# Transformer layer: attention, shared and routed experts, layer normalisations

A Trainium2 kernel in raw Bass, and a series of changes to it. Each change is traced through the code, then its result is given.

The kernel runs eight blocks of 512 rows through normalisation, sixteen attention heads, an output projection, a gate, a shared expert and 64 routed experts, and ends with a final normalisation. Each engine walks the same list of slots; `slot_work` issues the attention pieces of a slot, and `plan` adds background jobs such as weight splitting, the `x` chain and the post-attention chain. The weights of attention, the gate and the shared expert, and most activations, are held as a high and a low fp16 part, and a flag computed from the low weight bits chooses at run time whether the later projections issue the passes over the low weights. Buffers such as `QK`, `XT`, `PT` and the eight PSUM banks are reused, and explicit semaphore counts order each producer, reader and next writer. The last phase sums sixteen half-groups into the seven banks of `LB_`, takes statistics in `bP0` on the vector engine, and writes the normalised rows back into `fin`.

## The kernel

This version passes the check below. Parts that the changes do not touch are left out, as marked.

~~~python
from contextlib import ExitStack
import concourse.bass as bass
from concourse import mybir
F32 = mybir.dt.float32
F16 = mybir.dt.float16
U32 = mybir.dt.uint32
I32 = mybir.dt.int32
ALU = mybir.AluOpType
ACT = mybir.ActivationFunctionType
AX = mybir.AxisListType.X
NP = 8
NH = 16
NI = NP * NH
NU = 2 * NI
D = 256
E = 64
CAP = 96
NST = 8
SCALE = 128.0 ** -0.5
SX, SW, SV, SP_, SO = 4.0, 4.0, 2.0, 64.0, 128.0
SG, SA = 64.0, 64.0
GROUPS = (6, 7, 0, 1, 2, 3, 4, 5)
BATCH = ((0, 1), (2, 3, 4), (5, 6, 7), (8, 9, 10), (11, 12, 13), (14, 15))
MIXED = (13, 15)
PLAIN = [i for i in range(16) if i not in MIXED]
AHEAD = 4
POOL_LAST = ("s0 s1 s2 s3 s4 s5 s6 s7 x0 s8 x1 s9 x2 s10 x3 s11 x4 s12 x5 s13 x6 s14 x7 s15 "
             "x8 x9 x10 x11 x12 x14").split()
DVE_LAST = "b0 b1 b2 b3 b4 b5 v13 v15".split()
EPS = 1e-5
RSQRT_MAGIC = float(0x5F3759DF)
NOSIGN = 0x7FFF7FFF
FAR = 1.0e6
ROW = D + E + 1
NRING = 18
LATE = 6
INTO = {2: ("U", 18), 8: ("U", 19), 14: ("U", 20), 20: ("D", 6), 26: ("U", 21), 32: ("U", 22), 38: ("U",
        23), 44: ("D", 7)}
INTO.update({46 + 2 * g: ("W", g) for g in range(8)})
NB = 6
ORDER = {
# ... lines 42 to 53 left out
PAIRS = ("Q", "K", "V")
def lags(who, name):
    return [lag for part in ORDER[who] for n, lag in part if n == name]
FIRST = {n: max([1] + [(1 - lag) // 2 for who in ORDER for lag in lags(who, n)]) for n in PAIRS}
FIRST["V"] = max(FIRST["V"], 3)
FIRST.update({"O": 0})
WO_LAG = max(lags("pe", "WO"))
TAIL_AT = 2 * ((max(WO_LAG, max(lags("act", "O")), max(lags("dve", "O"))) - 3 + 1) // 2)
def pe_place(slot, name):
    return slot, [n for n, _ in ORDER["pe"][slot % 2]].index(name)
def slot_work(who, u, work):
    order, part = ORDER[who][u % 2], 0
    for j, (name, lag) in enumerate(order):
        w = u - lag
        if who in PLACE["x"]:
            work["at"](u, j)
        if name in FIRST:
            assert w % 2 == 0
            if FIRST[name] <= w // 2 < NI:
                work[name](w // 2)
        elif name == "bg":
            work[name](u, part, sum(n == "bg" for n, _ in order))
            part += 1
        elif 0 <= w < NU:
            work[name](w)
TURN_X = (11, 13)
PE_AT = (17, 19, 23, 31)
STORE_AT = (18, 20)
KEEP_AT = (22, 24)
PLACE = {
    "x": {
        "dve": ((1, 2), (1, 3), (1, 3), (1, 3), (2, 3), (2, 4), (3, 2), (3, 4), (4, 4), (4, 6), (4, 6), (5,
                1), (5, 2), (5, 2), (5, 4), (6, 1), (6, 1), (12, 0), (14, 0)),
# ... lines 87 to 103 left out
}
def places(chain, base):
    left = {who: iter(slots) for who, slots in PLACE[chain].items()}
    def at(who):
        slot, j = next(left[who])
        return base + slot, j
    return at
TAIL_ORDER = {
    'pe': ('U0 U1 U2 U3 c34 D0 c37 U4 c40 U5 U6 c73 U7 D1 U8 U9 U10 D2 U11 U12 U13 D3 U14 U15 U16 D4 U17 D5 '
            'c83'),
    'act': ('s0 c16 h0 s1 s2 c33 h1 h2 s3 c35 h3 y0 y1 c38 s4 c43 h4 s5 s6 h5 h6 s7 h7 y2 y3 s8 h8 s9 h9 s10 '
            'h10 y4 y5 s11 h11 s12 h12 s13 h13 y6 y7 s14 h14 s15 h15 s16 h16 y8 y9 s17 h17 y10 y11 c83'),
    'dve': ('c15 a0 c32 l0 a1 a2 l1 l2 a3 c36 l3 c42 a4 c58 l4 c72 a5 c75 a6 l5 l6 a7 l7 a8 l8 a9 l9 a10 l10 '
            'a11 l11 a12 l12 a13 l13 a14 l14 a15 l15 a16 l16 a17 l17 c83'),
}
def tail_work(who, chain, work):
    for name in TAIL_ORDER[who].split():
        if name[0] == "c":
            chain(int(name[1:]))
        else:
            work[name[0]](int(name[1:]))
REST = {(6, 11): 2, (6, 18): 5, (7, 8): 9, (7, 16): 12}
class Chain:
    def __init__(self, sem, plan):
        self.sem, self.plan, self.n = sem, plan, 0
        self.tail, self.tails = None, 0
    def step(self, engine, slot, fn, waits=(), alone=False):
        before = self.n
        self.n += 1
        if self.tail is not None and slot in (self.tail, self.tail + 101):
            slot = self.tail + self.tails
            self.tails += 1
        def run(eng):
            if not alone:
                eng.wait_ge(self.sem, before)
            for s, v in waits:
                eng.wait_ge(s, v)
            fn(eng).then_inc(self.sem, 1)
        self.plan[engine].setdefault(slot, []).append(run)
        return self.n
def build(nc, x, wc, wsc, wo_c, wo_s, bqkv, bo, gateT, sguT, sdT, ewT, ewd, out):
    ctx = ExitStack()
    with ctx:
        def sb(name, shape, dt=F32):
            return ctx.enter_context(nc.sbuf_tensor(name, shape, dt))
        def sem(name):
            return ctx.enter_context(nc.semaphore(name))
        bank = [ctx.enter_context(nc.psum_tensor(f"bank{i}", [128, 512], F32)) for i in range(8)]
        bS, bV, bO, bACC, bP0, bP1 = bank[0:2], bank[2], bank[3], bank[4:6], bank[6], bank[7]
        Hd = nc.dram_tensor("Hd", [4096, D], F32, kind="Internal").ap()
        Xd = nc.dram_tensor("Xd", [2048, D], F32, kind="Internal").ap()
        BUF = nc.dram_tensor("BUF", [CAP * E, ROW], F32, kind="Internal").ap()
        Y = [nc.dram_tensor(f"Y{i}", [4096, D], F32, kind="Internal").ap() for i in range(2)]
        X = sb("X", [128, 4, 4, D])
        W = sb("W", [128, 4, 2, 4096], F16)
        SCf = sb("SCf", [128, 1408])
        SSf = sb("SSf", [128, 1024])
        XN = sb("XN", [128, 4, D])
        RB = sb("RB", [128, 8192])
        RBh = RB[:, :].bitcast(F16)
        XT = RBh[:, 0:4096].rearrange("p (b l c n) -> p b l c n", b=2, l=2, c=2)
        QK = RB[:, 2048:4096].rearrange("p (b m n) -> p b m n", b=2, m=2)
        V = RBh[:, 8192:16384].rearrange("p (b l t n) -> p b l t n", b=2, l=2, t=4)
        P = sb("P", [128, 2, 512])
        PH = sb("PH", [128, 2, 2, 512], F16)
        PT = sb("PT", [128, 2, 2, 2, 2, 128], F16)
        O = sb("O", [128, 2, 512], F16)
        A = sb("A", [128, 4, D])
        RT = sb("RT", [128, 2, 4, ROW])
        HT = sb("HT", [128, NP, 2, 2, 512], F16)
        HTf = HT[:, :, :, :, :].rearrange("p g a b c -> p (g a b c)").bitcast(F32)
        stage = HTf.rearrange("p (k b n) -> p k b n", k=2, b=NST)
        SC_, SS_ = stage[:, 0, :, :], stage[:, 1, :, :]
# ... lines 177 to 195 left out
        ST = [st[:, k, :, :] for k in range(2)]
        MV = [mv[:, k, :, :] for k in range(2)]
        NW = [nw[:, k, :, :] for k in range(2)]
# ... lines 199 to 214 left out
        M = sb("M", [128, 4, E], F16)
        MC = sb("MC", [128, E], F16)
        Ms = sb("Ms", [128, E])
        L = sb("L", [128, E])
# ... lines 219 to 224 left out
        KP = Sx
# ... lines 226 to 230 left out
        def take(n, dt=F32):
            a = Wf[:, at[0]:at[0] + n]
            at[0] += n
            return a if dt == F32 else a.bitcast(dt)
# ... lines 235 to 243 left out
        BE = take(NB * ROW).rearrange("p (b n) -> p b n", b=NB)
        BT = take(2 * 192).rearrange("p (b n) -> p b n", b=2)
        sl2 = take(2 * 192).rearrange("p (b n) -> p b n", b=2)
        ac2 = take(2 * 192).rearrange("p (b j n) -> p b j n", b=2, j=2)
        OW = take(4 * 256).rearrange("p (b n) -> p b n", b=4)
        OUT95 = take(256)
        LB = take(ROW)
# ... lines 251 to 257 left out
        def flat(a, dims):
            return a.rearrange(dims).bitcast(F32)
        HW = [HTf[:, k * 1216:(k + 1) * 1216] for k in range(5)]
        WHOLE = {**{k: RB[:, k * 1216:(k + 1) * 1216] for k in range(6)}, 6: take(1216), 7: HW[0], 8: HW[1], 9: HW[2],
                 10: SCf[:, 0:1216], 15: RT[:, 0, :, :].rearrange("p t c -> p (t c)")[:, 0:1216], 16: HW[3], 17: HW[4]}
        EG = {b: a[:, 0:704] for b, a in WHOLE.items()}
        ED = {b: a[:, 704:1216] for b, a in WHOLE.items()}
# ... lines 265 to 271 left out
        YL = {g: HTf[:, g * 1024:(g + 1) * 1024].rearrange("p (t n) -> p t n", t=4) for g in range(LATE, NP)}
# ... lines 273 to 290 left out
        XC, PO, LC = Chain(s["xc"], plan), Chain(s["po"], plan), Chain(s["lc"], plan)
        PRO = -1
        END = NU + TAIL_AT + 3
# ... lines 294 to 296 left out
            def bn(t):
                return lambda eng: eng.bn_stats(ST[which][:, t, :], src(t))
            def bns(eng):
                for t in range(4):
                    r = bn(t)(eng)
                return r
            def ag(eng):
                for t in range(4):
                    r = eng.bn_aggr(MV[which][:, t, :], ST[which][:, t, :])
                return r
# ... lines 307 to 321 left out
        def normal(ch, which, at, dst, src, waits=()):
# ... lines 323 to 325 left out
            def one(t):
                return lambda eng: eng.activation(dst(t), src(t), ACT.Identity, bias=NW[which][:, 3, t:t + 1],
                                                  scale=NW[which][:, 1, t:t + 1])
            def four(eng):
                for t in range(4):
                    r = one(t)(eng)
                return r
            if at is whole or at is first:
                yield ch.step("act", at("act"), four, waits)
            else:
                for t in range(4):
                    yield ch.step("act", at("act"), one(t), () if t else waits, alone=t > 0)
        def whole(who):
            return END
        def first(who):
            return PRO
        def put(steps, *args):
            for n in steps(*args):
                pass
            return n
        p1_busy = {}
        def turn(ch, slot, at, src, c, dst, waits=(), wr=()):
            def pe(eng):
                for t in range(4):
                    r = eng.transpose(bP1[:, t * 128:(t + 1) * 128], src(t, c), ident[:, :])
                return r
            ch.step("pe", slot, pe, waits)
            ch.step("act", at("act"),
                    lambda e: e.activation(dst(0), bP1[:, :], ACT.Copy, scale=SX), wr)
            n = ch.step("dve", at("dve"),
                        lambda e: e.scalar_tensor_tensor(out=dst(1), in0=bP1[:, :], scalar=SX, in1=dst(0),
                                                         op0=ALU.mult, op1=ALU.subtract))
            p1_busy[slot] = (ch.sem, n)
        def k_place(i):
            return pe_place(2 * i + lags("pe", "K")[0], "K")
        def k_read(slot):
            return (s["kl"], sum(i < FIRST["K"] or k_place(i) < pe_place(slot, "bg") for i in range(NI)))
        def p1_read(i):
            if i < FIRST["K"]:
                return []
            before = [w for w in p1_busy if 0 <= w < END and pe_place(w, "bg") < k_place(i)]
            return [p1_busy[max(before)]] if before else []
        xt_ready = {}
        def x_jobs(bp):
            g = bp % 4
            base = (bp - 1) * 32
            def load(eng):
                if bp >= 4:
                    eng.wait_ge(s_x1[bp % 2], 32 * ((bp - 4) // 2 + 1))
                eng.dma_start(X[:, g, :, :], x[bp * 512:(bp + 1) * 512, :].rearrange("(t p) d -> p t d", p=128)
                              ).then_inc(s_x[g], 16)
            plan["sp"].setdefault(PRO if bp < 3 else base, []).append(load)
            at = places("x", base) if bp else first
            put(stats, XC, 0, at, lambda t: X[:, g, t, :], [(s_x[g], 16 * (bp // 4 + 1))])
            put(normal, XC, 0, at, lambda t: XN[:, t, :], lambda t: X[:, g, t, :])
            for c in range(2):
                slot = base + TURN_X[c] if bp else PRO
                w = [k_read(slot)] if bp else [(s["cg"], 2)]
                turn(XC, slot, at, lambda t, c: XN[:, t, c * 128:(c + 1) * 128], c,
                     lambda l, c=c: XT[:, bp % 2, l, c, :], w, [(s["k"], max(0, 16 * (bp - 1)))])
            xt_ready[bp] = XC.n
        wjobs = []
        for m, ch in [(0, 0), (1, 0), (2, 0), (2, 1), (3, 0), (0, 1), (1, 1), (2, 2), (3, 1),
                      (0, 2), (1, 2), (2, 3), (3, 2), (0, 3), (1, 3), (3, 3)]:
            wjobs += [(m, ch, 0), (m, ch, 1)]
        w_ready = {}
        def w_job(n):
            m, chn, c = wjobs[n]
            b = n % NST
            slot = PRO if n < 6 else {6: 0, 7: 1, 8: 1, 9: 2, 10: 3, 11: 3, 12: 4, 13: 4}.get(n, n - 10)
            def load(eng):
                if n >= NST:
                    eng.wait_ge(s["wl"], n - NST + 1)
                h = chn * 4 + c * 2
                for buf, q, o in ((SC_, wc, wo_c), (SS_, wsc, wo_s)):
                    if m < 3:
                        eng.dma_start(buf[:, b, :], q[m, c * 128:(c + 1) * 128, chn * 512:(chn + 1) * 512]
                                      ).then_inc(s_st[b], 16)
                    else:
                        eng.dma_start(buf[:, b, :].rearrange("p (h n) -> p h n", h=2),
                                      o[h * 128:(h + 2) * 128, :].rearrange("(h p) n -> p h n", p=128)
                                      ).then_inc(s_st[b], 16)
            cnt = 2 * (n // NST + 1)
            plan["sp"].setdefault(slot, []).append(load)
            if m < 3:
                o = c * 2048 + chn * 512
            else:
                o = (chn * 4 + c * 2) * 256
            hi, lo = W[:, m, 0, o:o + 512], W[:, m, 1, o:o + 512]
            def scaled(eng):
                eng.wait_ge(s_st[b], 16 * cnt)
                eng.tensor_tensor(SC_[:, b, :], SC_[:, b, :], SS_[:, b, :], ALU.mult).then_inc(s["wm"], 1)
            def high(eng):
                eng.wait_ge(s["wm"], n + 1)
                eng.activation(hi, SC_[:, b, :], ACT.Copy, scale=SW).then_inc(s["wh"], 1)
            def low(eng):
                eng.wait_ge(s["wh"], n + 1)
                eng.scalar_tensor_tensor(out=lo, in0=SC_[:, b, :], scalar=SW, in1=hi,
                                         op0=ALU.mult, op1=ALU.subtract).then_inc(s["wl"], 1)
                eng.wait_ge(s["wl"], n + 1)
                if n == 0:
                    eng.tensor_scalar(lowbits, lo.bitcast(U32), NOSIGN, None, ALU.bitwise_and).then_inc(s["lf"], 1)
                else:
                    eng.wait_ge(s["lf"], n)
                    eng.scalar_tensor_tensor(out=lowbits, in0=lo.bitcast(U32), scalar=NOSIGN, in1=lowbits,
                                             op0=ALU.bitwise_and, op1=ALU.bitwise_or).then_inc(s["lf"], 1)
            now = n < 14
            plan["pool"].setdefault(PRO if n < NST else slot, []).append(scaled)
            plan["act"].setdefault(slot if now else slot + 1, []).append(high)
            plan["dve"].setdefault(slot if now else slot + 2, []).append(low)
            w_ready[wjobs[n]] = n + 1
        def flag_jobs():
            def rows(eng):
                eng.wait_ge(s["lf"], 32)
                return eng.tensor_reduce(low1, lowbits, AX, ALU.max)
            LC.step("dve", 25, rows)
            LC.step("pe", 27, lambda e: e.transpose(bP1[0:1, 0:128], low1, ident[:, :]), [k_read(27)])
            n = LC.step("dve", 28, lambda e: e.tensor_reduce(low2, bP1[0:1, 0:128], AX, ALU.max))
            p1_busy[27] = (LC.sem, n)
            return LC.step("dve", 28, lambda e: e.tensor_scalar(low3, low2, 1.0, None, ALU.min))
        ht_ready, acc_free, a_free = {}, {}, {}
        def post_jobs(bp):
            g, base = bp % 4, (bp + 1) * 32
            rt = bp % 2
            last = bp + 1 == NP
            at = whole if last else places("p", base)
            def pe_at(k):
                return END if last else base + PE_AT[k]
# ... lines 454 to 473 left out
            n = put(normal, PO, 1, at, lambda t: RT[:, rt, t, 0:D], lambda t: X[:, g, t, :], w)
            def rows(d, h):
                o = bp * 512 + h * 256
                return d[o:o + 256, :].rearrange("(t p) d -> p t d", p=128)
            def store(eng, h, n=n):
                eng.wait_ge(s["po"], n)
                if bp and h == 0:
                    eng.wait_ge(s["hd"], 32 * bp)
                eng.dma_start(rows(Hd, h), RT[:, rt, 2 * h:2 * h + 2, 0:D]).then_inc(s["hd"], 16)
            def keep(eng, h, n=n):
                eng.wait_ge(s["po"], n)
                eng.dma_start(rows(Xd, h), X[:, g, 2 * h:2 * h + 2, :]).then_inc(s_x1[bp % 2], 16)
            for h in range(2):
                plan["sp"].setdefault(END + 100 if last else base + STORE_AT[h], []).append(
# ... lines 488 to 509 left out
            def gexp(eng):
                for t in range(4):
                    r = eng.activation(Sx[:, t, :], bP1[:, t * E:(t + 1) * E], ACT.Exp, bias=gm1[:, t:t + 1],
                                       scale=1.0 / (SX * SG), accum_out=gsum[:, t:t + 1])
                return r
# ... lines 515 to 521 left out
            def four(f):
                def run(eng):
                    for t in range(4):
                        r = f(eng, t)
                    return r
                return run
# ... lines 528 to 597 left out
        LOW_READY = flag_jobs()
# ... lines 599 to 602 left out
        A_FREE = a_free[NP - 1]
        LAST = END + 101
# ... lines 605 to 608 left out
        PO_END = PO.step("dve", LAST, lambda e: e.tensor_scalar(lix[:, :], lmax[:, :], -1.0, 0.0, ALU.add, ALU.max))
        def last_tokens(eng):
            eng.wait_ge(s["po"], PO_END)
            eng.wait_ge(s["hd"], 32 * NP)
            eng.indirect_dma_start(LB[0:E, 0:D], None, Hd, bass.IndirectOffsetOnAxis(ap=lix[:, 0:1], axis=0),
                                   bounds_check=4095, oob_is_err=False).then_inc(s["lb"], 16)
        plan["pool"].setdefault(END + 101, []).append(last_tokens)
        def last_rows(eng):
            eng.wait_ge(s["lb"], 16)
            eng.wait_ge(s["po"], PO_END)
            eng.wait_ge(s["bi"], 16 * 4)
            eng.dma_start(BUF[(CAP - 1) * E:CAP * E, :], LB[0:E, :]).then_inc(s["dd"], 16)
        plan["sp"].setdefault(END + 101, []).append(last_rows)
        LB_ = (bACC[0], bACC[1], bV, bO, bS[0], bS[1], bP1)
        NL = len(LB_)
        root = bP0[:, 0:64].rearrange("p (k t) -> p k t", k=2)
        MV_ = bP0[:, 128:192].rearrange("p (t n) -> p t n", n=2)
        def half(a, h):
            return a[:, 2 * h:2 * h + 2, :].rearrange("p t n -> p (t n)")
        def batch_of(i):
            return [i in b for b in BATCH].index(True)
        def place(i):
            return GROUPS[i // 2], i % 2
        def run_plan(who, eng, slot, k=0, n=1):
            fs = plan[who].get(slot, [])
            for f in fs[len(fs) * k // n:len(fs) * (k + 1) // n]:
                f(eng)
        SLOTS = range(0, END)
        def at_place(who, eng):
            return lambda u, j: [f(eng) for f in plan[who].get((u, j), [])]
        def chain_run(who, eng):
            done = [0]
            def run(n):
                for k in range(done[0], n):
                    run_plan(who, eng, END + k)
                done[0] = n
            return run
        GB = ((bS[0], bS[1]), (bV, bO))
        MT = (128, 128, 96)
        SHARED = [(sgh[:, 0, m, :, :], sgh[:, 1, m, :, :], sgf[:, m, :, :]) for m in range(2)] + [
            (sdh[:, 0, 0:2, :], sdh[:, 1, 0:2, :], sdf[:, 0:2, :]), (sdh[0:96, 0, 2, :], sdh[0:96, 1, 2, :], sdf[0:96, 2, :])]
        def up_bank(k):
            return GB[k % 2 if k < 3 * LATE else 1]
        block = ctx.enter_context(nc.Block())
        @block.sync
        def _(eng):
            eng.dma_start(bqk[:, :, :], bqkv).then_inc(s["cd"], 16)
            eng.dma_start(bo1[:, :], bo.rearrange("(a n) -> a n", a=1).broadcast_to([128, D])).then_inc(s["cd"], 16)
            eng.dma_start(gTf[:, :, :], gateT.rearrange("(c p) e -> p c e", p=128)).then_inc(s["gt"], 16)
            run_plan("sp", eng, PRO)
            def turn_p(w):
                eng.wait_ge(s["pl"], w + 1)
                if w >= 2:
                    eng.wait_ge(s["pv"], w - 1)
                eng.dma_start_transpose(PT[:, w % 2, :, :, :, :].rearrange("p l t c q -> p (l t c) q"),
                                        PH[:, w % 2, :, :].rearrange("p l n -> p (l n)")).then_inc(s_pt[w % 2], 16)
            work = {"T": turn_p, "bg": lambda *a: run_plan("sp", eng, *a)}
            for slot in SLOTS:
# ... lines 667 to 681 left out
                if 32 <= slot < 48 + 2 * (NP - LATE) and slot % 2 == 0:
# ... lines 683 to 686 left out
                    eng.dma_start(Y[1 if slot < 48 else 0][n * 512:(n + 1) * 512, :].rearrange("(k p) c -> p k c", p=128),
                                  zrow[:, 0:D].unsqueeze(1).broadcast_to([128, 4, D])).then_inc(s["yi"], 16)
            eng.wait_ge(s["wo"], NU)
            def expert_weights(e):
                b = e % NRING
# ... lines 692 to 706 left out
            for e in range(3, 7):
                eng.wait_ge(s["saf"], e - 1)
                expert_weights(e)
            eng.wait_ge(s["swl"], 4)
            eng.wait_ge(s["pl"], NU)
            eng.wait_ge(s["xc"], XC.n)
            for k in range(2):
                eng.wait_ge(s_pt[k], 16 * NI)
            eng.wait_ge(s["pv"], NU)
            eng.wait_ge(s["po"], A_FREE)
            for e in range(10, 15):
# ... lines 718 to 761 left out
            def c(ins, wait=False):
                ins.then_inc(s["cg"], 1)
                cg[0] += 1
                if wait:
                    eng.wait_ge(s["cg"], cg[0])
# ... lines 767 to 788 left out
            def p_low(w):
                eng.wait_ge(s["ph"], w + 1)
                eng.tensor_tensor(PH[:, w % 2, 1, :], P[:, w % 2, :], PH[:, w % 2, 0, :], ALU.subtract
                                  ).then_inc(s["pl"], 1)
# ... lines 793 to 826 left out
        def _(eng):
            PASS = ((0, 0), (0, 1), (1, 0))
            def passes(w, low):
                return [p for p in PASS if low or p[w] == 0]
            def proj_qk(i, m, low):
                bp, h = i // NH, i % NH
                bk_ = bP0 if m == 0 else bP1
                eng.wait_ge(s["xc"], xt_ready[bp])
                if bp == 0:
                    eng.wait_ge(s["wl"], w_ready[(m, h // 4, 1)])
                if m == 0:
                    eng.wait_ge(s["ql"], i)
                else:
                    eng.wait_ge(s["kl"], i)
                    for w in p1_read(i):
                        eng.wait_ge(*w)
                k, n = 0, 2 * len(passes(0, low))
                for c in range(2):
                    for a, b in passes(0, low):
                        r = eng.matmul(bk_[:, :], W[:, m, a, c * 2048 + h * 128:c * 2048 + (h + 1) * 128],
                                       XT[:, bp % 2, b, c, :], start=(k == 0), stop=(k == n - 1))
                        k += 1
                r.then_inc(s["q" if m == 0 else "k"], 1)
            def proj_v(j, low):
                g, t = j // 4, j % 4
                bp, hg = g // 4, g % 4
                eng.wait_ge(s["xc"], xt_ready[bp])
                if bp == 0:
                    eng.wait_ge(s["wl"], w_ready[(2, hg, 1)])
                eng.wait_ge(s["vl"], j)
                k, n = 0, 2 * len(passes(1, low))
                for c in range(2):
                    for a, b in passes(1, low):
                        r = eng.matmul(bV[:, :], XT[:, bp % 2, a, c, t * 128:(t + 1) * 128],
                                       W[:, 2, b, c * 2048 + hg * 512:c * 2048 + (hg + 1) * 512],
                                       start=(k == 0), stop=(k == n - 1))
                        k += 1
                r.then_inc(s["v"], 1)
            def scores(u):
                i, q = u // 2, u % 2
                if q == 0:
                    eng.wait_ge(s["ql"], i + 1)
                    eng.wait_ge(s["kl"], i + 1)
                if u >= 2:
# ... lines 871 to 875 left out
                r.then_inc(s["S"], 1)
            def pv(u):
                i, q = u // 2, u % 2
                h = i % NH
                if u % 8 == 0:
                    eng.wait_ge(s["vl"], 4 * (i // 4 + 1))
                eng.wait_ge(s_pt[u % 2], 16 * (u // 2 + 1))
                eng.wait_ge(s["ol"], i)
                k = 0
                for kc in range(2):
                    for a, b in PASS:
# ... lines 887 to 889 left out
                        k += 1
                r.then_inc(s["pv"], 1)
            def proj_o(u, low):
                i, q = u // 2, u % 2
                bp, h = i // NH, i % NH
                if bp == 0:
                    eng.wait_ge(s["wl"], w_ready[(3, h // 4, 1)])
                if h == 0 and bp:
                    eng.wait_ge(s["po"], acc_free[(bp - 1, q)])
                eng.wait_ge(s["ol"], i + 1)
                n = len(passes(1, low))
                for t in range(2):
                    for k, (a, b) in enumerate(passes(1, low)):
                        r = eng.matmul(bACC[q][:, t * 256:(t + 1) * 256], O[:, a, q * 256 + t * 128:q * 256 + (t + 1) * 128],
                                       W[:, 3, b, h * 256:(h + 1) * 256], start=(h == 0 and t == 0 and k == 0),
                                       stop=(h == NH - 1 and k == n - 1), skip_group_check=True)
                r.then_inc(s["wo"], 1)
            run_plan("pe", eng, PRO)
            for i in range(FIRST["Q"]):
                proj_qk(i, 0, True)
            for i in range(FIRST["K"]):
                proj_qk(i, 1, True)
            for j in range(FIRST["V"]):
                proj_v(j, True)
            def attention(slots, low):
                work = {"S": scores, "Q": lambda i: proj_qk(i, 0, low), "K": lambda i: proj_qk(i, 1, low),
                        "V": lambda j: proj_v(j, low), "WO": lambda w: proj_o(w, low), "PV": pv,
                        "bg": lambda *a: run_plan("pe", eng, *a)}
                for u in slots:
                    slot_work("pe", u, work)
            attention(range(0, 32), True)
            eng.wait_ge(s["lc"], LOW_READY)
            low = eng.value_load(low3[0:1, 0:1], min_val=0, max_val=1)
            with eng.If(low == 0):
                attention(range(32, END), False)
            with eng.Else():
                attention(range(32, END), True)
            def shared_up(k):
                g, j = divmod(k, 3)
                M_ = MT[j]
                if k == 0:
                    eng.wait_ge(s["swl"], 4)
                    eng.wait_ge(s["e"], NU)
                if k == 1:
                    eng.wait_ge(s["vl"], NI)
                    eng.wait_ge(s["ol"], NI)
                if k >= 2:
                    eng.wait_ge(s["saf"], k if k >= 3 * LATE else k - 1)
                if j == 0:
                    eng.wait_ge(s["po"], ht_ready[g])
                for m in range(2):
                    q = 0
                    for c in range(2):
                        for a, b in PASS:
                            r = eng.matmul(up_bank(k)[m][0:M_, :], sgh[:, a, m, c, j * 128:j * 128 + M_],
                                           HT[:, g, b, c, :], start=(q == 0), stop=(q == 5))
                            q += 1
                r.then_inc(s["sg"], 1)
            def shared_down(g):
                eng.wait_ge(s["sal"], 3 * (g + 1))
                for t in range(4):
                    if t % 2 == 0:
                        if g == 0:
                            eng.wait_ge(s["po"], acc_free[(NP - 1, t // 2)])
                        else:
                            eng.wait_ge(s["sy"], 2 * (g - 1) + t // 2 + 1)
                    q = 0
                    for j in range(3):
                        for a, b in PASS:
                            r = eng.matmul(bACC[t // 2][:, t % 2 * 256:(t % 2 + 1) * 256],
                                           ah[0:MT[j], g % 2, a, j, t * 128:(t + 1) * 128],
                                           sdh[0:MT[j], b, j, :], start=(q == 0), stop=(q == 8))
                            q += 1
                    r.then_inc(s["sdn"], 1)
            def w95_turn(g):
                if g == 0:
                    eng.wait_ge(s["sy"], 2 * NP)
                    eng.wait_ge(s["po"], PO_END)
                if g >= 2:
# ... lines 969 to 983 left out
            def e_up(e):
# ... lines 985 to 989 left out
                else:
                    eng.wait_ge(s["saf"], 3 * LATE)
                for m in range(2):
                    for j in range(2):
# ... lines 994 to 1010 left out
            for e in range(E + 2):
# ... lines 1012 to 1017 left out
                if e in INTO:
                    pe_piece[INTO[e][0]](INTO[e][1])
            eng.wait_ge(s["wtc"], NP)
            def last_part(i, part):
                g, h = place(i)
                if i >= NL and part != "sum" and (part == "yl" or g < LATE):
                    if i - NL in MIXED:
                        eng.wait_ge(s["fy"], MIXED.index(i - NL) + 1)
                    else:
                        eng.wait_ge(s["fn"], PLAIN.index(i - NL) + 1)
                if part == "sum":
                    eng.wait_ge(s["fa"], i + 1)
                for t in range(2):
                    n = 4 * g + 2 * h + t
                    lhs, rhs = {"yl": lambda: (ident[:, :], YL[g][:, 2 * h + t, :]),
                                "over": lambda: (W95T[:, n * 128:(n + 1) * 128], OUT95[0:E, :]),
                                "sum": lambda: (ident[:, :], fin[g][:, 0, 2 * h + t, :])}[part]()
                    r = eng.matmul(LB_[i % NL][:, t * 256:(t + 1) * 256], lhs, rhs,
                                   start=(t == 0 and (part == "yl" or part == "over" and g < LATE)),
                                   stop=(t == 1 and part == "sum"), skip_group_check=True)
                if part == "sum":
                    r.then_inc(s["fp"], 1)
            LATER = [i for i in range(2 * NP) if place(i)[0] >= LATE]
            for i in LATER:
                last_part(i, "yl")
            for k in range(4):
                eng.wait_ge(s_o95[k], 16 * E // 4)
            for i in range(AHEAD):
                last_part(i, "over")
            for i in range(2 * NP):
                last_part(i, "sum")
                if i + AHEAD < 2 * NP:
                    last_part(i + AHEAD, "over")
        @block.scalar
        def _(eng):
            def q_out(i):
                h = i % NH
                eng.wait_ge(s["q"], i + 1)
                if i >= 2:
                    eng.wait_ge(s["S"], 2 * i - 2)
                if i == 0:
                    eng.wait_ge(s["c0"], 2)
                eng.activation(QK[:, i % 2, 0, :], bP0[:, :], ACT.Identity, bias=bqk[:, 0, h:h + 1],
                               scale=SCALE / (SX * SW)).then_inc(s["ql"], 1)
            def v_high(j):
                eng.wait_ge(s["v"], j + 1)
                if j >= 8:
                    eng.wait_ge(s["pv"], 8 * (j // 4 - 1))
                eng.activation(V[:, j // 4 % 2, 0, j % 4, :], bV[:, :], ACT.Copy, scale=SV / (SX * SW)
                               ).then_inc(s["vh"], 1)
# ... lines 1068 to 1072 left out
            def o_high(i):
                h = i % NH
                eng.wait_ge(s["pv"], 2 * i + 2)
                if i >= 1:
                    eng.wait_ge(s["wo"], 2 * i)
# ... lines 1078 to 1088 left out
            def p_high(w):
                eng.wait_ge(s["pn"], w + 1)
                if w >= 2:
                    eng.wait_ge(s_pt[w % 2], 16 * (w // 2))
                eng.activation(PH[:, w % 2, 0, :], P[:, w % 2, :], ACT.Copy).then_inc(s["ph"], 1)
            work = {"O": o_high, "Q": q_out, "V": v_high,
                    "exp": exp, "P": p_high, "at": at_place("act", eng),
                    "bg": lambda *a: run_plan("act", eng, *a)}
            def shared_high(n):
                hi, f = SHARED[n][0], SHARED[n][2]
                if n == 0:
                    eng.wait_ge(s["sw"], 16 * 4)
                    eng.wait_ge(s["q"], NI)
                eng.activation(hi, f, ACT.Copy, scale=SG).then_inc(s["swh"], 1)
            for u in SLOTS:
                slot_work("act", u, work)
                if NU - 3 <= u <= NU:
                    shared_high(u - NU + 3)
            def act_silu(k):
                g, j = divmod(k, 3)
                eng.wait_ge(s["sg"], k + 1)
                if k >= 2:
                    eng.wait_ge(s["saf"], k - 1)
                eng.activation(sl[0:MT[j], k % 2, :], up_bank(k)[0][0:MT[j], :], ACT.Silu, scale=1.0 / (SX * SG)
                               ).then_inc(s["ssl"], 1)
# ... lines 1114 to 1119 left out
            def act_down(n):
                g, h = divmod(n, 2)
                eng.wait_ge(s["sdn"], 4 * g + 2 * h + 2)
                if 2 <= g < LATE:
                    eng.wait_ge(s_ys[g % 2], 16 * (g // 2))
                y = YL[g] if g >= LATE else yst[:, g % 2, :, :]
                eng.activation(y[:, 2 * h:2 * h + 2, :].rearrange("p t n -> p (t n)"), bACC[h][:, :],
                               ACT.Copy, scale=1.0 / (SA * SG)).then_inc(s["sy"], 1)
                if h and g < LATE:
                    eng.wait_ge(s["sy"], 2 * (g + 1))
                    eng.dma_start(Y[0][g * 512:(g + 1) * 512, :].rearrange("(t p) d -> p t d", p=128),
                                  yst[:, g % 2, :, :]).then_inc(s_ys[g % 2], 16)
            tail_work("act", chain_run("act", eng), {"s": act_silu, "h": act_high, "y": act_down})
            def w95_out(g):
                eng.wait_ge(s["wt"], g + 1)
                eng.activation(W95T[:, g * 512:(g + 1) * 512], bACC[g % 2][0:E, :], ACT.Copy).then_inc(s["wtc"], 1)
            def e_silu(e):
                eng.wait_ge(s["eg"], e + 1)
                if e >= 2:
                    eng.wait_ge(s["eac"], e - 1)
                eng.activation(sl2[0:88, e % 2, :], bS[e % 2][0:88, 0:192], ACT.Silu).then_inc(s["esl"], 1)
            def e_out(e):
                eng.wait_ge(s["eo"], e + 1)
# ... lines 1143 to 1157 left out
                        act_silu(n)
                    elif what == "D":
                        act_down(2 * n)
                        act_down(2 * n + 1)
                    else:
                        w95_out(n)
            for i in range(2 * NP):
                g, h = place(i)
                eng.wait_ge(s["fs"], batch_of(i) + 1)
                if i in MIXED:
                    if g < 4:
                        eng.wait_ge(s["xr"], 64)
                    else:
                        eng.wait_ge(s["po"], PO_END)
                for t in range(2):
                    c, k = 2 * i + t, 2 * h + t
                    if i in MIXED:
                        r = eng.activation(x1[g][:, k, :], x1[g][:, k, :], ACT.Identity, bias=fNW[:, 3, c:c + 1])
                    else:
                        r = eng.activation(fin[g][:, 0, k, :], LB_[i % NL][:, t * 256:(t + 1) * 256],
                                           ACT.Identity, bias=fNW[:, 3, c:c + 1], scale=fNW[:, 1, c:c + 1])
                r.then_inc(s["fb"] if i in MIXED else s["fn"], 1)
        @block.vector
        def _(eng):
            eng.wait_ge(s["cd"], 16 * 2)
            eng.tensor_scalar(bqk[:, 0, :], bqk[:, 0, :], SCALE, None, ALU.mult).then_inc(s["c0"], 1)
            eng.tensor_scalar(bqk[:, 2, :], bqk[:, 2, :], SO, None, ALU.mult).then_inc(s["c0"], 1)
            run_plan("dve", eng, PRO)
            def k_out(i):
# ... lines 1187 to 1192 left out
            def v_low(j):
                eng.wait_ge(s["vh"], j + 1)
                eng.scalar_tensor_tensor(out=V[:, j // 4 % 2, 1, j % 4, :], in0=bV[:, :], scalar=SV / (SX * SW),
                                         in1=V[:, j // 4 % 2, 0, j % 4, :], op0=ALU.mult, op1=ALU.subtract
                                         ).then_inc(s["vl"], 1)
            for i in range(FIRST["K"]):
                k_out(i)
            for j in range(FIRST["V"]):
                v_low(j)
            eng.wait_ge(s["gt"], 16)
            eng.tensor_scalar(gT[:, 0, :, :], gTf[:, :, :], SG, None, ALU.mult).then_inc(s["c0"], 1)
            eng.wait_ge(s["c0"], 3)
            eng.scalar_tensor_tensor(out=gT[:, 1, :, :], in0=gTf[:, :, :], scalar=SG, in1=gT[:, 0, :, :],
                                     op0=ALU.mult, op1=ALU.subtract).then_inc(s["c0"], 1)
            def recip(w):
                eng.wait_ge(s["e"], w + 1)
                eng.reciprocal(rr[:, w % 4, :], rs[:, w % 4, :]).then_inc(s["r"], 1)
            def row_max(u):
                eng.wait_ge(s["S"], u + 1)
                eng.tensor_reduce(nm0[:, u % 4, :], bS[u % 2][:, :].rearrange("p (t k) -> p t k", t=2), AX,
                                  ALU.max, negate=True).then_inc(s["mx"], 1)
            def o_low(i):
                h = i % NH
# ... lines 1216 to 1219 left out
            work = {"recip": recip, "max": row_max, "O": o_low,
                    "K": k_out, "V": v_low,
                    "at": at_place("dve", eng), "bg": lambda *a: run_plan("dve", eng, *a)}
            def shared_low(n):
                hi, lo, f = SHARED[n]
                eng.wait_ge(s["swh"], n + 1)
                eng.scalar_tensor_tensor(out=lo, in0=f, scalar=SG, in1=hi, op0=ALU.mult, op1=ALU.subtract
                                         ).then_inc(s["swl"], 1)
            for u in SLOTS:
                slot_work("dve", u, work)
                if NU - 2 <= u <= NU + 1:
                    shared_low(u - NU + 2)
            def dve_af(k):
                j = k % 3
                if k >= 2:
                    eng.wait_ge(s["sal"], k - 1)
                eng.wait_ge(s["ssl"], k + 1)
                eng.scalar_tensor_tensor(out=af[0:MT[j], k % 2, :], in0=up_bank(k)[1][0:MT[j], :],
                                         scalar=SA / (SX * SG), in1=sl[0:MT[j], k % 2, :],
                                         op0=ALU.mult, op1=ALU.mult).then_inc(s["saf"], 1)
            def dve_low(k):
                g, j = divmod(k, 3)
                eng.wait_ge(s["sah"], k + 1)
                eng.tensor_tensor(ah[0:MT[j], g % 2, 1, j, :], af[0:MT[j], k % 2, :],
                                  ah[0:MT[j], g % 2, 0, j, :], ALU.subtract).then_inc(s["sal"], 1)
            tail_work("dve", chain_run("dve", eng), {"a": dve_af, "l": dve_low})
            def e_rows(e):
                eng.wait_ge(s["et"], e + 1)
                if e >= 2:
                    eng.wait_ge(s["eg"], e - 1)
                eng.tensor_copy(BT[:, e % 2, :], bP0[:, 0:192]).then_inc(s["ebt"], 1)
                if e >= NB:
                    eng.wait_ge(s_ya[e % 2], 16 * ((e - NB) // 2 + 1))
# ... lines 1253 to 1269 left out
            def step(ins):
                ins.then_inc(s["fd"], 1)
                fd[0] += 1
                eng.wait_ge(s["fd"], fd[0])
            def last_stats(n):
# ... lines 1275 to 1291 left out
                eng.scalar_tensor_tensor(out=bias, in0=MV_[:, c0:c1, 0], scalar=-1.0, in1=y, op0=ALU.mult, op1=ALU.mult
                                         ).then_inc(s["fs"], 1)
            def last_mixed(i):
                g, h = place(i)
                eng.wait_ge(s["fb"], MIXED.index(i) + 1)
                for t in range(2):
                    c, k = 2 * i + t, 2 * h + t
# ... lines 1299 to 1304 left out
def kernel(**inputs):
# ... lines 1306 to 1329 left out
    args = [nc.dram_tensor(k, a.shape, _mybir.dt.from_np(a.dtype), kind="ExternalInput").ap()
            for k, a in arrays.items()]
    out = nc.dram_tensor("out_0", (4096, 256), _mybir.dt.float32, kind="ExternalOutput").ap()
# ... lines 1333 to 1336 left out
~~~

## The check

Each version is built for the chip and then run in the instruction-level simulator with its race detector on. The run must end, and the outputs must be finite and agree with the reference within bounds. A version can fail by a data race (a PSUM bank conflict among them), a semaphore race, a deadlock, NaN or inf, wrong values, a read of memory that it has not written, or a refusal by the build. The simulator fills memory that was never written with NaN and refuses most reads of bytes that still belong to an earlier tile.

## Change 1, to the kernel above

~~~diff
--- before.py
+++ after.py
@@ -16,6 +16,10 @@
 E = 64
 CAP = 96
 NST = 8
+W_AT = (0, 0, 1, 2, 2, 3, 4, 5, 5, 6, 7, 7, 8, 9, 10, 10, 11, 12, 12, 13, 14, 15, 15, 16)
+W_LEAD = (1, 1, 2)
+FLAG_AT = 19
+BRANCH_AT = 24
 SCALE = 128.0 ** -0.5
 SX, SW, SV, SP_, SO = 4.0, 4.0, 2.0, 64.0, 128.0
 SG, SA = 64.0, 64.0
@@ -24,6 +28,7 @@
 MIXED = (13, 15)
 PLAIN = [i for i in range(16) if i not in MIXED]
 AHEAD = 4
+REPEATS = 8
 POOL_LAST = ("s0 s1 s2 s3 s4 s5 s6 s7 x0 s8 x1 s9 x2 s10 x3 s11 x4 s12 x5 s13 x6 s14 x7 s15 "
              "x8 x9 x10 x11 x12 x14").split()
 DVE_LAST = "b0 b1 b2 b3 b4 b5 v13 v15".split()
@@ -77,6 +82,7 @@
         elif 0 <= w < NU:
             work[name](w)
 TURN_X = (11, 13)
+X_SHIFT = 12
 PE_AT = (17, 19, 23, 31)
 STORE_AT = (18, 20)
 KEEP_AT = (22, 24)
@@ -375,11 +381,12 @@
                 eng.dma_start(X[:, g, :, :], x[bp * 512:(bp + 1) * 512, :].rearrange("(t p) d -> p t d", p=128)
                               ).then_inc(s_x[g], 16)
             plan["sp"].setdefault(PRO if bp < 3 else base, []).append(load)
-            at = places("x", base) if bp else first
+            begin = base + (X_SHIFT if bp == 1 else 0)
+            at = places("x", begin) if bp else first
             put(stats, XC, 0, at, lambda t: X[:, g, t, :], [(s_x[g], 16 * (bp // 4 + 1))])
             put(normal, XC, 0, at, lambda t: XN[:, t, :], lambda t: X[:, g, t, :])
             for c in range(2):
-                slot = base + TURN_X[c] if bp else PRO
+                slot = begin + TURN_X[c] if bp else PRO
                 w = [k_read(slot)] if bp else [(s["cg"], 2)]
                 turn(XC, slot, at, lambda t, c: XN[:, t, c * 128:(c + 1) * 128], c,
                      lambda l, c=c: XT[:, bp % 2, l, c, :], w, [(s["k"], max(0, 16 * (bp - 1)))])
@@ -392,7 +399,7 @@
         def w_job(n):
             m, chn, c = wjobs[n]
             b = n % NST
-            slot = PRO if n < 6 else {6: 0, 7: 1, 8: 1, 9: 2, 10: 3, 11: 3, 12: 4, 13: 4}.get(n, n - 10)
+            slot = PRO if n < 6 else n - 6 if n < NST else W_AT[n - NST]
             def load(eng):
                 if n >= NST:
                     eng.wait_ge(s["wl"], n - NST + 1)
@@ -406,7 +413,7 @@
                                       o[h * 128:(h + 2) * 128, :].rearrange("(h p) n -> p h n", p=128)
                                       ).then_inc(s_st[b], 16)
             cnt = 2 * (n // NST + 1)
-            plan["sp"].setdefault(slot, []).append(load)
+            plan["sp"].setdefault(slot if n < NST else max(0, slot - W_LEAD[0]), []).append(load)
             if m < 3:
                 o = c * 2048 + chn * 512
             else:
@@ -429,20 +436,20 @@
                     eng.wait_ge(s["lf"], n)
                     eng.scalar_tensor_tensor(out=lowbits, in0=lo.bitcast(U32), scalar=NOSIGN, in1=lowbits,
                                              op0=ALU.bitwise_and, op1=ALU.bitwise_or).then_inc(s["lf"], 1)
-            now = n < 14
+            act_at, dve_at = (slot, slot) if n < NST else (slot + W_LEAD[1], slot + W_LEAD[2])
             plan["pool"].setdefault(PRO if n < NST else slot, []).append(scaled)
-            plan["act"].setdefault(slot if now else slot + 1, []).append(high)
-            plan["dve"].setdefault(slot if now else slot + 2, []).append(low)
+            plan["act"].setdefault(act_at, []).append(high)
+            plan["dve"].setdefault(dve_at, []).append(low)
             w_ready[wjobs[n]] = n + 1
         def flag_jobs():
             def rows(eng):
                 eng.wait_ge(s["lf"], 32)
                 return eng.tensor_reduce(low1, lowbits, AX, ALU.max)
-            LC.step("dve", 25, rows)
-            LC.step("pe", 27, lambda e: e.transpose(bP1[0:1, 0:128], low1, ident[:, :]), [k_read(27)])
-            n = LC.step("dve", 28, lambda e: e.tensor_reduce(low2, bP1[0:1, 0:128], AX, ALU.max))
-            p1_busy[27] = (LC.sem, n)
-            return LC.step("dve", 28, lambda e: e.tensor_scalar(low3, low2, 1.0, None, ALU.min))
+            LC.step("dve", FLAG_AT, rows)
+            LC.step("pe", FLAG_AT + 2, lambda e: e.transpose(bP1[0:1, 0:128], low1, ident[:, :]), [k_read(FLAG_AT + 2)])
+            n = LC.step("dve", FLAG_AT + 3, lambda e: e.tensor_reduce(low2, bP1[0:1, 0:128], AX, ALU.max))
+            p1_busy[FLAG_AT + 2] = (LC.sem, n)
+            return LC.step("dve", FLAG_AT + 3, lambda e: e.tensor_scalar(low3, low2, 1.0, None, ALU.min))
         ht_ready, acc_free, a_free = {}, {}, {}
         def post_jobs(bp):
             g, base = bp % 4, (bp + 1) * 32
@@ -921,9 +928,9 @@
             eng.wait_ge(s["lc"], LOW_READY)
             low = eng.value_load(low3[0:1, 0:1], min_val=0, max_val=1)
             with eng.If(low == 0):
-                attention(range(32, END), False)
+                attention(range(BRANCH_AT, END), False)
             with eng.Else():
-                attention(range(32, END), True)
+                attention(range(BRANCH_AT, END), True)
             def shared_up(k):
                 g, j = divmod(k, 3)
                 M_ = MT[j]
@@ -1042,11 +1049,13 @@
                 last_part(i, "yl")
             for k in range(4):
                 eng.wait_ge(s_o95[k], 16 * E // 4)
-            for i in range(AHEAD):
+            for i in range(NL):
                 last_part(i, "over")
+            for _ in range(REPEATS):
+                eng.matmul(bP0[:, 256:512], ident[:, :], YL[LATE][:, 0, :], start=True, stop=True)
             for i in range(2 * NP):
                 last_part(i, "sum")
-                if i + AHEAD < 2 * NP:
+                if NL <= i + AHEAD < 2 * NP:
                     last_part(i + AHEAD, "over")
         @block.scalar
         def _(eng):
~~~

The change moves the weight loads, the low-bits flag and the first slot of both branches on `low` to earlier slots, shifts the block-1 `x` chain, issues `NL` "over" parts up front and adds repeated matmuls into `bP0`. Two things are to be checked: whether the matmuls into `bP0[:, 256:512]` leave `root` and `MV_` intact, and whether the `attention` ranges on the tensor engine cover each slot exactly once.

`root` takes columns 0 to 63 of `bP0` and `MV_` columns 128 to 191, while the repeated matmuls write 256 to 511. All eight stand in front of `last_part(0, "sum")`. The Trainium skill's TensorE page has matmuls complete in program order, so every `fp` count comes after them. This place holds.

`attention(range(0, 32), True)` is unchanged, while both branches now begin at `BRANCH_AT`, 24, so slots 24 to 31 are issued twice. Take the first repeated `scores` with `q == 0`, index 2i. Its waits, `ql` and `kl` at i + 1 and `e` at 2i - 1, passed in the first run.

That run went on to index 2i + 6 or beyond, so `S` reaches 2i + 7. `QK` has two buffers, and by the rule in `q_out` an `S` of 2(i + 4) - 2 = 2i + 6 frees the buffer of i for i + 4. `k_out(i + 4)`, under the same rule, may by then write the K half that the repeated matmul reads. `scores` had asked for `kl` of i + 4, which covers `k_out` only up to i + 3. The vector engine's write and this read are unordered.

Verdict: it fails with a data race.

Result: the version failed with a data race.

~~~text
RaceCondition: Single-core race (core 0)
READ(RB) without proper synchronization with prior op WRITE(RB) which is DVE instruction #228, but this READ is only synchronized with DVE instructions through #224.
Prior Instruction I-26522 : DVE TensorScalarPtr wait:S[s_S]>=30 out=[dt.float32@RB_set+2560:[[8192, 128], [1, 512]]] in=[dt.float32@bank7_set:[[512, 128], [1, 512]], 0.0625, dt.float32@bqk_set+16:[[48, 128], [1, 1]]] op0=AluOpType.mult reverse0=False op1=AluOpType.add reverse1=False apply_transpose=False is_tensor_scalar_addr=False is_scalar_tensor_tensor=False is_tensor_tensor_scan=False negate_second_output=False  update:S[s_kl]++1
[cut]
~~~

## Change 2, to the kernel above

~~~diff
--- before.py
+++ after.py
@@ -1161,22 +1161,22 @@
                         act_down(2 * n + 1)
                     else:
                         w95_out(n)
-            for i in range(2 * NP):
-                g, h = place(i)
-                eng.wait_ge(s["fs"], batch_of(i) + 1)
-                if i in MIXED:
-                    if g < 4:
+            for h in range(2 * NP):
+                g = h // 2
+                eng.wait_ge(s["fs"], batch_of(g) + 1)
+                if h in MIXED:
+                    if h < 8:
                         eng.wait_ge(s["xr"], 64)
                     else:
                         eng.wait_ge(s["po"], PO_END)
                 for t in range(2):
-                    c, k = 2 * i + t, 2 * h + t
-                    if i in MIXED:
+                    c, k = 2 * h + t, h % 2 * 2 + t
+                    if h in MIXED:
                         r = eng.activation(x1[g][:, k, :], x1[g][:, k, :], ACT.Identity, bias=fNW[:, 3, c:c + 1])
                     else:
-                        r = eng.activation(fin[g][:, 0, k, :], LB_[i % NL][:, t * 256:(t + 1) * 256],
+                        r = eng.activation(fin[g][:, 0, k, :], LB_[h % 7][:, t * 256:(t + 1) * 256],
                                            ACT.Identity, bias=fNW[:, 3, c:c + 1], scale=fNW[:, 1, c:c + 1])
-                r.then_inc(s["fb"] if i in MIXED else s["fn"], 1)
+                r.then_inc(s["fb"] if h in MIXED else s["fn"], 1)
         @block.vector
         def _(eng):
             eng.wait_ge(s["cd"], 16 * 2)
~~~

The change rewrites the scalar engine's final loop to run over `h`, deriving `g` as `h // 2` and the rest of its indices and waits from `h` and `g`. Two things are to be checked: whether `g` selects the `fin` and `x1` group that `place` assigns to the same step, and whether the wait on `fs` covers the batch that writes the `fNW` columns being read.

`GROUPS` is `(6, 7, 0, 1, 2, 3, 4, 5)`, so `place(0)` is group 6, while `h // 2` at h = 0 is group 0. The first activation therefore writes `fin[0][:, 0, 0, :]`. By `place(4)` the tensor engine's "sum" part 4 reads those elements, after `fa >= 5`. Group 0 lies below `LATE`, so `act_down` sent its rows to `Y[0]` in DRAM, and a DMA has to bring them back into `fin[0]`.

The only wait that the loop puts in front of the write is `fs` of `batch_of(0) + 1`, which is 1. `BATCH[0]` is `(0, 1)`; both steps belong to group 6, and their sums need `fa` of 1 and 2. A count of 1 in `fs` says nothing about the load into `fin[0]`, so the scalar engine and that load write the same bytes unordered.

The `fNW` wait is wrong as well: h = 2 reads columns 4 and 5 of `BATCH[1]` but waits for `batch_of(1) + 1`, again 1. That fault begins at h = 2, after the write at h = 0.

Verdict: it fails with a data race.

Result: the version failed with a data race.

~~~text
RaceCondition: Single-core race (core 0)
WRITE(RB) without proper synchronization with prior op WRITE(RB) that updates s_fl0 to 16, but this WRITE only waited on s_fl0 >= 0. The prior op is SDMA packets on HWDGE queue of SP (qSPDynamicHW) engines 0,1,2,3,4,5,6,7,8,9,10,11,12,13,14,15 (#638 on engine 0).
Prior Instruction I-1541 :  SP DMACopy out=[dt.float32@RB_set:[[8192, 128], [256, 4], [1, 256]]] in=[dt.float32@Y0_set:[[256, 128], [32768, 4], [1, 256]]] queue=qSPDynamicHW mode=Copy oob_is_err=True cce_op=AluOpType.bypass single_packet=False ant_dge_precooked=True  update:S[s_fl0]+=16
[cut]
~~~

## Change 3, to the kernel above

This one passes the check and is taken as given; a later change starts from it.

~~~diff
--- before.py
+++ after.py
@@ -16,6 +16,10 @@
 E = 64
 CAP = 96
 NST = 8
+W_AT = (0, 0, 1, 2, 2, 3, 4, 5, 5, 6, 7, 7, 8, 9, 10, 10, 11, 12, 12, 13, 14, 15, 15, 16)
+W_LEAD = (1, 1, 2)
+FLAG_AT = 19
+BRANCH_AT = 24
 SCALE = 128.0 ** -0.5
 SX, SW, SV, SP_, SO = 4.0, 4.0, 2.0, 64.0, 128.0
 SG, SA = 64.0, 64.0
@@ -24,6 +28,7 @@
 MIXED = (13, 15)
 PLAIN = [i for i in range(16) if i not in MIXED]
 AHEAD = 4
+REPEATS = 8
 POOL_LAST = ("s0 s1 s2 s3 s4 s5 s6 s7 x0 s8 x1 s9 x2 s10 x3 s11 x4 s12 x5 s13 x6 s14 x7 s15 "
              "x8 x9 x10 x11 x12 x14").split()
 DVE_LAST = "b0 b1 b2 b3 b4 b5 v13 v15".split()
@@ -77,6 +82,7 @@
         elif 0 <= w < NU:
             work[name](w)
 TURN_X = (11, 13)
+X_SHIFT = 12
 PE_AT = (17, 19, 23, 31)
 STORE_AT = (18, 20)
 KEEP_AT = (22, 24)
@@ -375,11 +381,12 @@
                 eng.dma_start(X[:, g, :, :], x[bp * 512:(bp + 1) * 512, :].rearrange("(t p) d -> p t d", p=128)
                               ).then_inc(s_x[g], 16)
             plan["sp"].setdefault(PRO if bp < 3 else base, []).append(load)
-            at = places("x", base) if bp else first
+            begin = base + (X_SHIFT if bp == 1 else 0)
+            at = places("x", begin) if bp else first
             put(stats, XC, 0, at, lambda t: X[:, g, t, :], [(s_x[g], 16 * (bp // 4 + 1))])
             put(normal, XC, 0, at, lambda t: XN[:, t, :], lambda t: X[:, g, t, :])
             for c in range(2):
-                slot = base + TURN_X[c] if bp else PRO
+                slot = begin + TURN_X[c] if bp else PRO
                 w = [k_read(slot)] if bp else [(s["cg"], 2)]
                 turn(XC, slot, at, lambda t, c: XN[:, t, c * 128:(c + 1) * 128], c,
                      lambda l, c=c: XT[:, bp % 2, l, c, :], w, [(s["k"], max(0, 16 * (bp - 1)))])
@@ -392,7 +399,7 @@
         def w_job(n):
             m, chn, c = wjobs[n]
             b = n % NST
-            slot = PRO if n < 6 else {6: 0, 7: 1, 8: 1, 9: 2, 10: 3, 11: 3, 12: 4, 13: 4}.get(n, n - 10)
+            slot = PRO if n < 6 else n - 6 if n < NST else W_AT[n - NST]
             def load(eng):
                 if n >= NST:
                     eng.wait_ge(s["wl"], n - NST + 1)
@@ -406,7 +413,7 @@
                                       o[h * 128:(h + 2) * 128, :].rearrange("(h p) n -> p h n", p=128)
                                       ).then_inc(s_st[b], 16)
             cnt = 2 * (n // NST + 1)
-            plan["sp"].setdefault(slot, []).append(load)
+            plan["sp"].setdefault(slot if n < NST else max(0, slot - W_LEAD[0]), []).append(load)
             if m < 3:
                 o = c * 2048 + chn * 512
             else:
@@ -429,20 +436,20 @@
                     eng.wait_ge(s["lf"], n)
                     eng.scalar_tensor_tensor(out=lowbits, in0=lo.bitcast(U32), scalar=NOSIGN, in1=lowbits,
                                              op0=ALU.bitwise_and, op1=ALU.bitwise_or).then_inc(s["lf"], 1)
-            now = n < 14
+            act_at, dve_at = (slot, slot) if n < NST else (slot + W_LEAD[1], slot + W_LEAD[2])
             plan["pool"].setdefault(PRO if n < NST else slot, []).append(scaled)
-            plan["act"].setdefault(slot if now else slot + 1, []).append(high)
-            plan["dve"].setdefault(slot if now else slot + 2, []).append(low)
+            plan["act"].setdefault(act_at, []).append(high)
+            plan["dve"].setdefault(dve_at, []).append(low)
             w_ready[wjobs[n]] = n + 1
         def flag_jobs():
             def rows(eng):
                 eng.wait_ge(s["lf"], 32)
                 return eng.tensor_reduce(low1, lowbits, AX, ALU.max)
-            LC.step("dve", 25, rows)
-            LC.step("pe", 27, lambda e: e.transpose(bP1[0:1, 0:128], low1, ident[:, :]), [k_read(27)])
-            n = LC.step("dve", 28, lambda e: e.tensor_reduce(low2, bP1[0:1, 0:128], AX, ALU.max))
-            p1_busy[27] = (LC.sem, n)
-            return LC.step("dve", 28, lambda e: e.tensor_scalar(low3, low2, 1.0, None, ALU.min))
+            LC.step("dve", FLAG_AT, rows)
+            LC.step("pe", FLAG_AT + 2, lambda e: e.transpose(bP1[0:1, 0:128], low1, ident[:, :]), [k_read(FLAG_AT + 2)])
+            n = LC.step("dve", FLAG_AT + 3, lambda e: e.tensor_reduce(low2, bP1[0:1, 0:128], AX, ALU.max))
+            p1_busy[FLAG_AT + 2] = (LC.sem, n)
+            return LC.step("dve", FLAG_AT + 3, lambda e: e.tensor_scalar(low3, low2, 1.0, None, ALU.min))
         ht_ready, acc_free, a_free = {}, {}, {}
         def post_jobs(bp):
             g, base = bp % 4, (bp + 1) * 32
@@ -917,13 +924,13 @@
                         "bg": lambda *a: run_plan("pe", eng, *a)}
                 for u in slots:
                     slot_work("pe", u, work)
-            attention(range(0, 32), True)
+            attention(range(0, BRANCH_AT), True)
             eng.wait_ge(s["lc"], LOW_READY)
             low = eng.value_load(low3[0:1, 0:1], min_val=0, max_val=1)
             with eng.If(low == 0):
-                attention(range(32, END), False)
+                attention(range(BRANCH_AT, END), False)
             with eng.Else():
-                attention(range(32, END), True)
+                attention(range(BRANCH_AT, END), True)
             def shared_up(k):
                 g, j = divmod(k, 3)
                 M_ = MT[j]
@@ -1042,11 +1049,13 @@
                 last_part(i, "yl")
             for k in range(4):
                 eng.wait_ge(s_o95[k], 16 * E // 4)
-            for i in range(AHEAD):
+            for i in range(NL):
                 last_part(i, "over")
+            for _ in range(REPEATS):
+                eng.matmul(bP0[:, 256:512], ident[:, :], YL[LATE][:, 0, :], start=True, stop=True)
             for i in range(2 * NP):
                 last_part(i, "sum")
-                if i + AHEAD < 2 * NP:
+                if NL <= i + AHEAD < 2 * NP:
                     last_part(i + AHEAD, "over")
         @block.scalar
         def _(eng):
~~~

## Change 4, on top of change 3

This one passes the check and is taken as given; later changes start from it.

~~~diff
--- before.py
+++ after.py
@@ -24,14 +24,14 @@
 SX, SW, SV, SP_, SO = 4.0, 4.0, 2.0, 64.0, 128.0
 SG, SA = 64.0, 64.0
 GROUPS = (6, 7, 0, 1, 2, 3, 4, 5)
-BATCH = ((0, 1), (2, 3, 4), (5, 6, 7), (8, 9, 10), (11, 12, 13), (14, 15))
-MIXED = (13, 15)
+BATCH = ((0, 1), (2, 3), (4, 5, 6), (7, 8, 9), (10, 11, 12), (13, 14, 15))
+MIXED = (9, 11, 13, 15)
 PLAIN = [i for i in range(16) if i not in MIXED]
-AHEAD = 4
+AHEAD = 2
 REPEATS = 8
-POOL_LAST = ("s0 s1 s2 s3 s4 s5 s6 s7 x0 s8 x1 s9 x2 s10 x3 s11 x4 s12 x5 s13 x6 s14 x7 s15 "
-             "x8 x9 x10 x11 x12 x14").split()
-DVE_LAST = "b0 b1 b2 b3 b4 b5 v13 v15".split()
+POOL_LAST = ("s0 s1 s2 s3 s4 s5 s6 s7 s8 s9 s10 x0 s11 x1 s12 x2 s13 x3 s14 x4 s15 x5 x6 x7 "
+             "x8 x10 x12 x14").split()
+DVE_LAST = "b0 b1 b2 b3 b4 v9 b5 v11 v13 v15".split()
 EPS = 1e-5
 RSQRT_MAGIC = float(0x5F3759DF)
 NOSIGN = 0x7FFF7FFF
@@ -115,12 +115,11 @@
         return base + slot, j
     return at
 TAIL_ORDER = {
-    'pe': ('U0 U1 U2 U3 c34 D0 c37 U4 c40 U5 U6 c73 U7 D1 U8 U9 U10 D2 U11 U12 U13 D3 U14 U15 U16 D4 U17 D5 '
-            'c83'),
-    'act': ('s0 c16 h0 s1 s2 c33 h1 h2 s3 c35 h3 y0 y1 c38 s4 c43 h4 s5 s6 h5 h6 s7 h7 y2 y3 s8 h8 s9 h9 s10 '
-            'h10 y4 y5 s11 h11 s12 h12 s13 h13 y6 y7 s14 h14 s15 h15 s16 h16 y8 y9 s17 h17 y10 y11 c83'),
-    'dve': ('c15 a0 c32 l0 a1 a2 l1 l2 a3 c36 l3 c42 a4 c58 l4 c72 a5 c75 a6 l5 l6 a7 l7 a8 l8 a9 l9 a10 l10 '
-            'a11 l11 a12 l12 a13 l13 a14 l14 a15 l15 a16 l16 a17 l17 c83'),
+    'pe': ('U2 U3 c34 U4 c37 U5 c40 D0 U6 U7 c59 U8 U9 D1 U10 U11 U12 D2 U13 U14 U15 D3 c73 U16 U17 D4 D5 c83'),
+    'dve': ('c17 a0 c19 l0 c22 a1 c32 l1 a2 c36 a3 c39 l2 l3 c42 a4 c53 a5 c56 l4 c58 a6 l5 c60 a7 c61 l6 c63 l7 c65 '
+            'a8 a9 l8 c67 l9 a10 c69 l10 a11 c71 l11 a12 a13 l12 c72 a14 c74 l13 l14 c75 a15 l15 a16 a17 l16 l17 c83'),
+    'act': ('c16 s0 h0 s1 h1 s2 c35 s3 h2 h3 c43 s4 s5 h4 h5 s6 y0 h6 s7 s8 h7 y1 s9 h8 h9 s10 y2 s11 h10 s12 y3 h11 '
+            's13 h12 y4 s14 s15 h13 y5 h14 y6 y7 s16 h15 h16 s17 h17 y8 y9 y10 y11 c83'),
 }
 def tail_work(who, chain, work):
     for name in TAIL_ORDER[who].split():
@@ -128,6 +127,8 @@
             chain(int(name[1:]))
         else:
             work[name[0]](int(name[1:]))
+EARLY = (256, 258)
+SPLIT_AT = (253, 253, 255, 256)
 REST = {(6, 11): 2, (6, 18): 5, (7, 8): 9, (7, 16): 12}
 class Chain:
     def __init__(self, sem, plan):
@@ -650,12 +651,12 @@
                     run_plan(who, eng, END + k)
                 done[0] = n
             return run
-        GB = ((bS[0], bS[1]), (bV, bO))
+        GB = ((bV, bP0), (bS[0], bS[1]), (bV, bO))
         MT = (128, 128, 96)
         SHARED = [(sgh[:, 0, m, :, :], sgh[:, 1, m, :, :], sgf[:, m, :, :]) for m in range(2)] + [
             (sdh[:, 0, 0:2, :], sdh[:, 1, 0:2, :], sdf[:, 0:2, :]), (sdh[0:96, 0, 2, :], sdh[0:96, 1, 2, :], sdf[0:96, 2, :])]
         def up_bank(k):
-            return GB[k % 2 if k < 3 * LATE else 1]
+            return GB[k % 2 if k < 3 * LATE else 2]
         block = ctx.enter_context(nc.Block())
         @block.sync
         def _(eng):
@@ -918,27 +919,16 @@
                 proj_qk(i, 1, True)
             for j in range(FIRST["V"]):
                 proj_v(j, True)
-            def attention(slots, low):
-                work = {"S": scores, "Q": lambda i: proj_qk(i, 0, low), "K": lambda i: proj_qk(i, 1, low),
-                        "V": lambda j: proj_v(j, low), "WO": lambda w: proj_o(w, low), "PV": pv,
-                        "bg": lambda *a: run_plan("pe", eng, *a)}
-                for u in slots:
-                    slot_work("pe", u, work)
-            attention(range(0, BRANCH_AT), True)
-            eng.wait_ge(s["lc"], LOW_READY)
-            low = eng.value_load(low3[0:1, 0:1], min_val=0, max_val=1)
-            with eng.If(low == 0):
-                attention(range(BRANCH_AT, END), False)
-            with eng.Else():
-                attention(range(BRANCH_AT, END), True)
             def shared_up(k):
                 g, j = divmod(k, 3)
                 M_ = MT[j]
                 if k == 0:
-                    eng.wait_ge(s["swl"], 4)
+                    eng.wait_ge(s["swl"], 2)
+                    eng.wait_ge(s["vl"], NI)
+                    eng.wait_ge(s["ql"], NI)
+                if k == 1:
                     eng.wait_ge(s["e"], NU)
-                if k == 1:
-                    eng.wait_ge(s["vl"], NI)
+                if k == 3 * LATE:
                     eng.wait_ge(s["ol"], NI)
                 if k >= 2:
                     eng.wait_ge(s["saf"], k if k >= 3 * LATE else k - 1)
@@ -952,7 +942,24 @@
                                            HT[:, g, b, c, :], start=(q == 0), stop=(q == 5))
                             q += 1
                 r.then_inc(s["sg"], 1)
+            def attention(slots, low):
+                work = {"S": scores, "Q": lambda i: proj_qk(i, 0, low), "K": lambda i: proj_qk(i, 1, low),
+                        "V": lambda j: proj_v(j, low), "WO": lambda w: proj_o(w, low), "PV": pv,
+                        "bg": lambda *a: run_plan("pe", eng, *a)}
+                for u in slots:
+                    if u in EARLY:
+                        shared_up(EARLY.index(u))
+                    slot_work("pe", u, work)
+            attention(range(0, BRANCH_AT), True)
+            eng.wait_ge(s["lc"], LOW_READY)
+            low = eng.value_load(low3[0:1, 0:1], min_val=0, max_val=1)
+            with eng.If(low == 0):
+                attention(range(BRANCH_AT, END), False)
+            with eng.Else():
+                attention(range(BRANCH_AT, END), True)
             def shared_down(g):
+                if g == 0:
+                    eng.wait_ge(s["swl"], 4)
                 eng.wait_ge(s["sal"], 3 * (g + 1))
                 for t in range(4):
                     if t % 2 == 0:
@@ -1049,13 +1056,11 @@
                 last_part(i, "yl")
             for k in range(4):
                 eng.wait_ge(s_o95[k], 16 * E // 4)
-            for i in range(NL):
+            for i in range(AHEAD):
                 last_part(i, "over")
-            for _ in range(REPEATS):
-                eng.matmul(bP0[:, 256:512], ident[:, :], YL[LATE][:, 0, :], start=True, stop=True)
             for i in range(2 * NP):
                 last_part(i, "sum")
-                if NL <= i + AHEAD < 2 * NP:
+                if i + AHEAD < 2 * NP:
                     last_part(i + AHEAD, "over")
         @block.scalar
         def _(eng):
~~~

## Change 5, on top of change 4

~~~diff
--- before.py
+++ after.py
@@ -1056,12 +1056,18 @@
                 last_part(i, "yl")
             for k in range(4):
                 eng.wait_ge(s_o95[k], 16 * E // 4)
-            for i in range(AHEAD):
+            def repeat(n):
+                for _ in range(n):
+                    eng.matmul(bP0[:, 256:512], ident[:, :], YL[LATE][:, 0, :], start=True, stop=True)
+            for i in range(NL):
                 last_part(i, "over")
+            repeat(REPEATS)
             for i in range(2 * NP):
                 last_part(i, "sum")
-                if i + AHEAD < 2 * NP:
+                if NL <= i + AHEAD < 2 * NP:
                     last_part(i + AHEAD, "over")
+                elif i % 2 == 1:
+                    repeat(1)
         @block.scalar
         def _(eng):
             def q_out(i):
@@ -1116,8 +1122,9 @@
                 eng.activation(hi, f, ACT.Copy, scale=SG).then_inc(s["swh"], 1)
             for u in SLOTS:
                 slot_work("act", u, work)
-                if NU - 3 <= u <= NU:
-                    shared_high(u - NU + 3)
+                for n, at in enumerate(SPLIT_AT):
+                    if at == u:
+                        shared_high(n)
             def act_silu(k):
                 g, j = divmod(k, 3)
                 eng.wait_ge(s["sg"], k + 1)
@@ -1241,8 +1248,9 @@
                                          ).then_inc(s["swl"], 1)
             for u in SLOTS:
                 slot_work("dve", u, work)
-                if NU - 2 <= u <= NU + 1:
-                    shared_low(u - NU + 2)
+                for n, at in enumerate(SPLIT_AT):
+                    if at + 1 == u:
+                        shared_low(n)
             def dve_af(k):
                 j = k % 3
                 if k >= 2:
~~~

The change issues `NL` "over" parts up front, adds `repeat` matmuls before and between the "sum" parts, and places `shared_high` and `shared_low` by `SPLIT_AT`. Two things are to be checked: whether every `repeat` write to `bP0[:, 256:512]` is compatible with the use of `root` and `MV_`, and whether each "over" part starts only after the earlier readers of its `LB_` bank finish.

`bP0` is `bank[6]`: `root` and `MV_` lie in columns 0 to 63 and 128 to 191, and a repeat writes 256 to 511 on all 128 partitions. The Trainium skill's PSUM page forbids two engines in one bank and quadrant at once, whatever the columns. The eight repeats before `last_part(0, "sum")` complete before any `fp` count, since matmuls finish in program order.

With `AHEAD` 2 and `NL` 7, i = 1 and i = 3 reach `repeat(1)`, because 3 and 5 are below 7. Sum 1 raises `fp` to 2, which completes `BATCH[0]`, so the vector engine may aggregate into `MV_`. The repeats come after that count and raise none of their own. Between them the tensor engine waits only for `fa` of 3 and 4. Their writes and the `MV_` writes share bank 6 unordered. The repeat at i = 15 even follows the last `fp`.

The "over" parts are sound: the first seven use seven banks behind the `s_o95` waits, and part 7, after sum 5, waits for `fn >= 1` from step 0.

Verdict: it fails with a data race.

Result: the version failed with a data race.

~~~text
PsumBankConflict: PSUM bank conflict (core 0): DVE WRITE(bank6) and the earlier PE WRITE(bank6) both use PSUM bank 6, partitions 0-31, and nothing orders them: the earlier instruction is PE instruction #6580 and engine DVE is only synchronized with PE instructions through #6574. Two engines may not access one 2048-byte PSUM bank within the same 32-partition quadrant at the same time, reads included and whether or not their bytes overlap (here partitions 0-127 on PE and 0-127 on DVE): the bank is one single-ported RAM per partition and the hardware does not arbitrate. On trn2 the NEFF runs to completion and NRT reports TRAINIUM_NC_ERROR_TYPE_PSUM_COLLISION (NRT_EXEC_COMPLETED_WITH_ERR, code 1004), a colliding read can return corrupted data and a colliding Activation or DVE write is mostly dropped; measured for every pairing of a PE write, an Activation read or write and a DVE read or write in one block, clean across quadrants and across banks. Order the two with a semaphore wait, or put them on different banks. (neuron-cc's scheduler fences such pairs, in a pass concourse does not run; Tile serializes the accesses to each PSUM bank.)
[cut]
~~~
